# A change to a kernel

A Trainium2 kernel in Tile for eight cores. Each change is traced through the code before it is run; then its result is given, and at the end why.

## The reference

~~~python
import numpy as np
import jax
import jax.numpy as jnp
def _softmax(x, axis=-1):
    return jax.nn.softmax(x, axis=axis)
def _gelu(x):
    return jax.nn.gelu(x, approximate=True)
def _silu(x):
    return jax.nn.silu(x)
def _sigmoid(x):
    return jax.nn.sigmoid(x)
def _layernorm(x, axis=-1, eps=1e-05):
    m = jnp.mean(x, axis=axis, keepdims=True)
    v = jnp.var(x, axis=axis, keepdims=True)
    return (x - m) / jnp.sqrt(v + eps)
def _scatter_add(tgt, idx, src, axis=0):
    return tgt.at[idx].add(src)
def _segment_sum(src, seg, n):
    return jax.ops.segment_sum(src, seg, n)
kernel_name = 'mk_seq_postln_d1_jaxref_r8_2de4f1'
def setup_float32(seed: int=0):
    np.random.seed(seed)
    _w = jnp.asarray
    def _L0_attn_setup():
        import jax, jax.numpy as jnp
        import numpy as np
        B, S, D = (8, 512, 128)
        H, DK, DV, L = (8, 64, 64, 32)
        key = jax.random.key(0)
        ks = jax.random.split(key, 6)
        x = jax.random.normal(ks[0], (B, S, D), dtype=jnp.float32)
        sd = 1.0 / np.sqrt(D)
        Wq = jax.random.normal(ks[1], (D, H * DK), dtype=jnp.float32) * sd
        Wk = jax.random.normal(ks[2], (D, H * DK), dtype=jnp.float32) * sd
        Wv = jax.random.normal(ks[3], (D, H * DV), dtype=jnp.float32) * sd
        betas = jax.random.normal(ks[4], (1, H, 1, DV), dtype=jnp.float32)
        Wo = jax.random.normal(ks[5], (H * DV, D), dtype=jnp.float32) * (1.0 / np.sqrt(H * DV))
        return {'x': x, 'Wq': Wq, 'Wk': Wk, 'Wv': Wv, 'betas': betas, 'Wo': Wo}
    _L0_attn_in = _L0_attn_setup()
    def _L0_ffn_setup():
        import jax, jax.numpy as jnp
        import numpy as np
        B, S, H, F, E = (4, 256, 128, 512, 8)
        key = jax.random.key(0)
        ks = jax.random.split(key, 8)
        s = 1.0 / np.sqrt(H)
        sf = 1.0 / np.sqrt(F)
        return {'x': jax.random.normal(ks[0], (B, S, H), jnp.float32), 'wr': jax.random.uniform(ks[1], (H, E), jnp.float32, -s, s), 'br': jax.random.uniform(ks[2], (E,), jnp.float32, -s, s), 'w1': jax.random.uniform(ks[3], (E, H, F), jnp.float32, -s, s), 'b1': jax.random.uniform(ks[4], (E, F), jnp.float32, -s, s), 'w2': jax.random.uniform(ks[5], (E, F, H), jnp.float32, -sf, sf), 'b2': jax.random.uniform(ks[6], (E, H), jnp.float32, -sf, sf)}
    _L0_ffn_in = _L0_ffn_setup()
    _d = {'L0_attn_x': _L0_attn_in['x'], 'L0_attn_Wq': _L0_attn_in['Wq'], 'L0_attn_Wk': _L0_attn_in['Wk'], 'L0_attn_Wv': _L0_attn_in['Wv'], 'L0_attn_betas': _L0_attn_in['betas'], 'L0_attn_Wo': _L0_attn_in['Wo'], 'L0_ffn_wr': _L0_ffn_in['wr'], 'L0_ffn_br': _L0_ffn_in['br'], 'L0_ffn_w1': _L0_ffn_in['w1'], 'L0_ffn_b1': _L0_ffn_in['b1'], 'L0_ffn_w2': _L0_ffn_in['w2'], 'L0_ffn_b2': _L0_ffn_in['b2']}
    _x0 = _d['L0_attn_x']
    _d['L0_attn_x'] = jax.random.normal(jax.random.fold_in(jax.random.key(0), 1), (1, 2048, 128), dtype=_x0.dtype)
    del _x0
    return _d
def reference_float32(L0_attn_x, L0_attn_Wq, L0_attn_Wk, L0_attn_Wv, L0_attn_betas, L0_attn_Wo, L0_ffn_wr, L0_ffn_br, L0_ffn_w1, L0_ffn_b1, L0_ffn_w2, L0_ffn_b2):
    def _L0_attn_ref(x, Wq, Wk, Wv, betas, Wo):
        import jax, jax.numpy as jnp
        import numpy as np
        B, S, D = (8, 512, 128)
        H, DK, DV, L = (8, 64, 64, 32)
        b, s, d = x.shape
        n_seq = s // L
        xs = x.reshape(b, n_seq, L, d)
        def proj(W, dh):
            p = xs @ W
            return p.reshape(b, n_seq, L, H, dh).transpose(1, 0, 3, 2, 4)
        q = proj(Wq, DK)
        k = proj(Wk, DK)
        v = proj(Wv, DV)
        scale = 1.0 / np.sqrt(DK)
        gate = jax.nn.sigmoid(betas)
        mem0 = jnp.zeros((b, H, DK, DV), dtype=x.dtype)
        z0 = jnp.ones((b, H, DK, 1), dtype=x.dtype) / DK
        def step(carry, inp):
            mem, z = carry
            q_s, k_s, v_s = inp
            sq = jax.nn.elu(q_s) + 1.0
            att_mem = sq @ mem / (sq @ z)
            sk = jax.nn.elu(k_s) + 1.0
            mem = mem + jnp.einsum('bhlk,bhlv->bhkv', sk, v_s)
            z = z + sk.sum(axis=-2, keepdims=True).transpose(0, 1, 3, 2)
            att_dot = jax.nn.softmax(jnp.einsum('bhik,bhjk->bhij', q_s, k_s) * scale, axis=-1)
            att = att_dot @ v_s
            att = gate * att_mem + (1.0 - gate) * att
            return ((mem, z), att)
        _, outs = jax.lax.scan(step, (mem0, z0), (q, k, v))
        out = outs.transpose(1, 0, 3, 2, 4).reshape(b, s, H * DV)
        return out @ Wo
    def _L0_ffn_ref(x, wr, br, w1, b1, w2, b2):
        import jax, jax.numpy as jnp
        import numpy as np
        B, S, H, F, E = (4, 256, 128, 512, 8)
        scores = jnp.einsum('bsh,he->bse', x, wr) + br
        expert_id = jnp.argmax(scores, axis=-1)
        h = jnp.einsum('bsh,ehf->ebsf', x, w1) + b1[:, None, None, :]
        h = jax.nn.gelu(h, approximate=False)
        y = jnp.einsum('ebsf,efh->ebsh', h, w2) + b2[:, None, None, :]
        one_hot = jax.nn.one_hot(expert_id, E, dtype=x.dtype)
        out = jnp.einsum('ebsh,bse->bsh', y, one_hot)
        return out
    x = L0_attn_x
    x = _layernorm(x + _L0_attn_ref(x, L0_attn_Wq, L0_attn_Wk, L0_attn_Wv, L0_attn_betas, L0_attn_Wo), axis=-1)
    x = _layernorm(x + _L0_ffn_ref(x, L0_ffn_wr, L0_ffn_br, L0_ffn_w1, L0_ffn_b1, L0_ffn_w2, L0_ffn_b2), axis=-1)
    return x
_drawn_inputs = setup_float32
def setup_float32(seed=0):
    import zlib
    import numpy as np
    out = dict(_drawn_inputs(seed))
    spreads = {}
    factors = {'L0_ffn_b1': 3.144}
    for name, (base, spread) in spreads.items():
        noise = np.random.default_rng([zlib.crc32(name.encode()), seed]).standard_normal(out[name].shape)
        drawn = base * np.exp(spread * noise) if base else spread * noise
        out[name] = jnp.asarray(drawn.astype(out[name].dtype))
    for name, factor in factors.items():
        out[name] = (out[name] * factor).astype(out[name].dtype)
    return out
def setup_inputs():
    return {k: jnp.asarray(v).astype(jnp.bfloat16) for k, v in setup_float32(0).items()}
def reference(**inputs):
    out = reference_float32(**{k: v.astype(jnp.float32) for k, v in inputs.items()})
    return jax.tree.map(lambda v: v.astype(jnp.bfloat16), out)
~~~

## The kernel

This version passes the check below. Parts that the changes do not touch are left out, as marked.

~~~python
import numpy as np
import ml_dtypes
import concourse.bass as bass
from concourse import mybir
BF = mybir.dt.bfloat16
F32 = mybir.dt.float32
U32 = mybir.dt.uint32
AF = mybir.ActivationFunctionType
ALU = mybir.AluOpType
AX = mybir.AxisListType
def input_shard_spec():
    return {"L0_attn_x": (None, ("core_a", "core_b", "hbm"), None)}
CAP = 64
def _consts():
    p = np.arange(128)
    ident = np.eye(128, dtype=np.float32)
    cen = np.concatenate([ident - 1.0 / 128.0, np.zeros((128, 8), np.float32), np.full((128, 4), 1.0 / 128.0, np.float32)], axis=1)
    p4 = 4.0 ** np.arange(8)
# ... lines 19 to 25 stand in the diff
    z0[:, :, 64] = 1.0 / 64.0
    win = np.zeros((128, 15, 128), np.float32)
    win[:, 8:] = ident[:, None, :]
    bf = ml_dtypes.bfloat16
    misc = np.concatenate([cen, z0.reshape(128, 260), small, lower], axis=1)
    return misc.astype(bf), stab.astype(bf), blk.astype(bf), win.reshape(128, 1920).astype(bf)
def kernel(tc, ins, outs):
    nc = tc.nc
    x, out = ins["L0_attn_x"], outs[0]
    c_misc, c_k, c_blk, c_win = _consts()
    d_misc = nc.inline_tensor(c_misc, name="cst_misc")
    d_k = nc.inline_tensor(c_k, name="cst_k")
    d_blk = nc.inline_tensor(c_blk, name="cst_blk")
    d_win = nc.inline_tensor(c_win, name="cst_win")
    PE = nc.tensor
    V = nc.vector
    S = nc.scalar
    G = nc.gpsimd
    SY = nc.sync
    with tc.sbuf_pool(name="sb", bufs=1) as sb, tc.psum_pool(name="ps", bufs=1) as ps, tc.manual_schedule():
        PS = ps.tile([128, 4096], F32, offset=0, name="PS")
        def R(b, c0, n):
            return PS[:, b * 512 + c0:b * 512 + c0 + n]
        def RB(b, c0, n):
            return R(b, c0, n // 2).bitcast(BF)
        def R2(b, c0, n):
            return PS[:, b * 512:b * 512 + 1024].rearrange("p (r f) -> p r f", r=2)[:, :, c0:c0 + n]
        def T(shape, name, dt=BF):
            return sb.tile(shape, dt, name=name)
        def T2(shape, name, dt=BF):
            return [sb.tile(shape, dt, name=f"{name}{t}") for t in range(2)]
        xt = T([128, 2, 128], "xt")
        wq = T([128, 512], "wq")
        wk = T([128, 512], "wk")
        wv = T([128, 512], "wv")
        wo = T([128, 4, 128], "wo")
        bet = T([128, 4], "bet")
        wr = T([128, 8], "wr")
        brb = T([128, 8], "brb")
        w1 = T([128, 8, 512], "w1")
        w2 = T([128, 8, 512], "w2")
        b1p = T([128, 512], "b1p")
        b2p = T([128, 128], "b2p")
        idt = T([128, 128], "idt")
        misc = T([128, 560], "misc")
        stab = T([128, 512], "stab")
        blk = T([128, 512], "blk")
        dg = T([128, 8, 128], "dg")
        ident = idt[:]
        cen = misc[:, 0:128]
        cmat = misc[:, 0:136]
        z0 = misc[:, 140:400]
# ... lines 78 to 84 stand in the diff
        S.dma_start(out=wv[:], in_=ins["L0_attn_Wv"][:, :])
        SY.dma_start(out=wq[:], in_=ins["L0_attn_Wq"][:, :])
        SY.dma_start(out=bet[:], in_=ins["L0_attn_betas"][0, :, 0, :].rearrange("(c r) d -> (r d) c", r=2))
        SY.dma_start(out=wo[:], in_=ins["L0_attn_Wo"][:, :].rearrange("(c p) f -> p c f", p=128))
        SY.dma_start(out=wr[:], in_=ins["L0_ffn_wr"][:, :])
        SY.dma_start(out=misc[:], in_=d_misc[:, :])
        S.preload_act_table_set("natural_log_exp_and_others")
        inv = T([128, 128], "inv")
        zer = T([128, 260], "zer")
        vg = T2([128, 8, 65], "vg")
        V.memset(inv[:], 1.0 / 128.0)
        ones = T([128, 128], "ones")
        V.memset(ones[:], 1.0)
        V.memset(zer[:], 0.0)
        for t in range(2):
            V.memset(vg[t][:, :, 64:65], 1.0)
        G.memset(idt[:], 0.0)
        G.affine_select(out=idt[:], in_=idt[:], pattern=[[-1, 128]], compare_op=ALU.not_equal, fill=1.0, base=0, channel_multiplier=1)
        pid = G.partition_id()
        G.dma_start(out=dg[:].rearrange("p a b -> p (a b)"), in_=d_win[:, bass.ds(pid * 128, 1024)])
        G.memset(b1p[:], 0.0)
        G.memset(b2p[:], 0.0)
        G.memset(blk[:], 0.0)
        SY.dma_start(out=stab[:], in_=d_k[:, :])
        SY.dma_start(out=blk[0:8, :], in_=d_blk[:, :])
        SY.dma_start(out=brb[:], in_=ins["L0_ffn_br"][:].partition_broadcast(128))
        SY.dma_start(out=b1p[0:8, :], in_=ins["L0_ffn_b1"][:, :])
        SY.dma_start(out=b2p[0:8, :], in_=ins["L0_ffn_b2"][:, :])
        w1d = ins["L0_ffn_w1"][:, :, :].rearrange("e d f -> d e f")
        w2d = ins["L0_ffn_w2"][:, :, :].rearrange("e (p c) h -> p e (c h)", c=4)
        ones4 = ones[:].unsqueeze(1).to_broadcast([128, 4, 128])
# ... lines 116 to 118 left out
        def warm(b, c0, k):
            for _ in range(k):
                PE.matmul(R(b, c0, 252).rearrange("p (a f) -> p a f", a=2), inv[:], ones[:, 0:126].unsqueeze(1).to_broadcast([128, 2, 126]), start=False, stop=False, skip_group_check=True)
        def addone(b):
            PE.matmul(R(b, 0, 512).rearrange("p (a f) -> p a f", a=4), inv[:], ones4, start=True, stop=False, skip_group_check=True)
        TK = [slice(0, 128), slice(128, 256)]
        def f4(ap):
            return ap.rearrange("p (a f) -> p a f", a=4)
        fill(7, 2)
        addone(2)
        addone(3)
        for t in range(2):
            PE.transpose(RB(0, 64 * t, 128), xt[:, t, :], ident)
        xT = T([128, 256], "xT")
        V.tensor_copy(xT[:], RB(0, 0, 256))
        sk = T2([128, 512], "sk")
        ek = T2([128, 512], "ek")
        for t in range(2):
            PE.matmul(R(2 + t, 0, 512), xT[:, TK[t]], wk[:], start=False, stop=True, skip_group_check=True)
        for t in range(2):
            PE.matmul(R(4 + t, 0, 512), xT[:, TK[t]], wv[:], start=True, stop=True)
        def v3(t):
            return R(4 + t, 0, 512).rearrange("p (h d) -> p h d", h=8)
        for t in range(2):
            S.activation(ek[t][:], R(2 + t, 0, 512), AF.Exp, bias=-1.0)
            V.scalar_tensor_tensor(sk[t][:], ek[t][:], 1.0, R(2 + t, 0, 512), ALU.min, ALU.max)
        for t in range(2):
            S.activation(vg[t][:, :, 0:64], v3(t), AF.Copy)
        kT = T2([128, 4, 128], "kT")
        qT = T2([128, 4, 128], "qT")
        eq = T2([128, 4, 128], "eq")
        sqT = T2([128, 4, 128], "sqT")
        def proj_k(t):
# ... lines 152 to 171 stand in the diff
        copy_q(0)
        exp_q(0)
        gt2 = T([128, 2, 4], "gt2", F32)
        gate = gt2[:, 0]
        gat1 = gt2[:, 1]
        clo = T([128, 8], "clo")
        woT = T([128, 4, 128], "woT")
        wof = T([128, 4, 128], "wof", F32)
        wsm = T([128, 4, 9], "wsm", F32)
        woat = T([128, 2, 4, 136], "woat")
        wolt = T([128, 2, 4, 8], "wolt")
        grt = T([128, 2, 4, 8], "grt", F32)
        woa = [woat[:, 0], woat[:, 1]]
        wol = [wolt[:, 0], wolt[:, 1]]
        def gates():
            S.activation(gate, bet[:], AF.Exp, scale=-1.0)
        def gates2(i):
            if i == 0:
                V.tensor_scalar(gate, gate, 1.0, None, ALU.add)
            elif i == 1:
                V.reciprocal(gate, gate)
            else:
                V.tensor_scalar(gat1, gate, -1.0, 1.0, ALU.mult, ALU.add)
        def wo_tr():
            for c in range(4):
                PE.transpose(RB(7, 64 * c, 128), wo[:, c, :], ident)
        def wr_mm():
            PE.matmul(R(6, 260, 8), cen, wr[:], start=True, stop=True)
        def wr_hi():
            V.tensor_copy(misc[:, 128:136], R(6, 260, 8))
        def wr_lo():
            V.tensor_tensor(clo[:], R(6, 260, 8), misc[:, 128:136], ALU.subtract)
        def wo_copy():
            S.activation(woT[:], RB(7, 0, 512).rearrange("p (a f) -> p a f", a=4), AF.Copy)
        def wo_mul():
            for c in range(4):
                o = R(6, 272 + c * 16, 9)
                PE.matmul(o, woT[:, c, :], misc[:, 128:137], start=True, stop=False, skip_group_check=True)
                PE.matmul(o[:, 0:8], woT[:, c, :], clo[:], start=False, stop=True, skip_group_check=True)
        def wo_f():
            S.activation(wsm[:], R(6, 272, 64).rearrange("p (a f) -> p a f", a=4)[:, :, 0:9], AF.Copy)
        def wo_gate():
            G.tensor_tensor(wof[:], wo[:], wsm[:, :, 8:9].to_broadcast([128, 4, 128]), ALU.subtract)
            G.tensor_tensor(woa[1][:, :, 0:128], wof[:], gat1.unsqueeze(2).to_broadcast([128, 4, 128]), ALU.mult)
            for k in range(2):
                G.tensor_tensor(grt[:, k], wsm[:, :, 0:8], gt2[:, k].unsqueeze(2).to_broadcast([128, 4, 8]), ALU.mult)
            G.tensor_copy(woat[:, :, :, 128:136], grt[:])
            G.tensor_tensor(wolt[:], grt[:], woat[:, :, :, 128:136], ALU.subtract)
            G.tensor_tensor(woa[0][:, :, 0:128], wof[:], gate.unsqueeze(2).to_broadcast([128, 4, 128]), ALU.mult)
        def hs(h):
            return slice(64 * (h % 2), 64 * (h % 2) + 64)
        def tot():
            for h in range(8):
                f = 65 * (h // 2)
                for t in range(2):
                    PE.matmul(R(6, f, 65)[hs(h), :], sk[t][:, h * 64:h * 64 + 64], vg[t][:, h, :], start=(t == 0), stop=(t == 1))
        def tot0():
            for h in range(8):
                PE.matmul(R(7, 65 * (h // 2), 65)[hs(h), :], sk[0][:, h * 64:h * 64 + 64], vg[0][:, h, :], start=True, stop=True)
        tb = T2([128, 130], "tb")
        t0b = T([128, 4, 65], "t0b")
        every = T2([128, 8, 130], "every")
        fin = T2([128, 128], "fin")
        allo = T2([64, 8, 2, 128], "allo")
        def scores(t):
            for pr in range(4):
                for s in range(4):
                    for par in range(2):
                        r = slice(64 * par, 64 * par + 64)
# ... lines 241 to 247 stand in the diff
                    pr = h // 2
                    PE.matmul(R(sbk[t][pr // 2], 195 * (pr % 2) + 65 * (s - 1), 65)[hs(h), :], sk[t][0:32 * s, h * 64:h * 64 + 64], vg[t][0:32 * s, h, :], start=True, stop=True)
        def copy_states(t, half, e):
            o = stb[t][:, 2 * half:2 * half + 2].rearrange("p a s f -> p (a s f)")
            i = R(sbk[t][half], 0, 390)
            if e == "A":
                S.activation(o, i, AF.Copy)
            else:
                V.tensor_copy(o, i)
        mx = T2([128, 2, 4], "mx", F32)
        sd = T2([128, 2, 4, 32], "sd", F32)
        P = T2([128, 2, 4, 32], "P")
        Pn = T2([128, 2, 4, 32], "Pn")
        PT = T2([128, 2, 4, 32], "PT")
        sm = T2([128, 2, 4], "sm", F32)
        def sm_max(t):
            v = R2(4, 128 * t, 128).rearrange("p r (a k) -> p r a k", a=4)
            V.tensor_reduce(mx[t][:], v, AX.X, ALU.max)
        def sm_sub(t):
            v = R2(4, 128 * t, 128).rearrange("p r (a k) -> p r a k", a=4)
            V.tensor_tensor(sd[t][:], v, mx[t][:].unsqueeze(3).to_broadcast([128, 2, 4, 32]), ALU.subtract)
        def sm_exp(t):
            S.activation(P[t][:], sd[t][:], AF.Exp, scale=0.125)
        def sm_sum(t):
            V.tensor_reduce(sm[t][:], P[t][:], AX.X, ALU.add)
        def sm_rec(t):
            V.reciprocal(sm[t][:], sm[t][:])
        def sm_mul(t, e):
            e.tensor_tensor(Pn[t][:], P[t][:], sm[t][:].unsqueeze(3).to_broadcast([128, 2, 4, 32]), ALU.mult)
# ... lines 277 to 293 stand in the diff
            b0, b1 = nbk[t]
            v = PS[:].rearrange("p (b f) -> p b f", b=8)[:, b0:b1 + 1:b1 - b0, 0:260]
            return v.rearrange("p r (a k) -> p r a k", a=4)
        def mem_local(t):
            for par in range(2):
                r = slice(64 * par, 64 * par + 64)
                if t == 0:
                    PE.matmul(nv(t, par)[0:32, :], sqT[t][r, 0, 0:32], zer[r, :], start=True, stop=False, skip_group_check=True)
                else:
                    for pr in range(4):
                        PE.matmul(nv(t, par, 65 * pr, 65), sqT[t][r, pr, :], t0b[r, pr, :], start=(pr == 0), stop=False, skip_group_check=True)
            for pr in range(4):
                for s in (1, 2, 3):
                    for par in range(2):
                        r = slice(64 * par, 64 * par + 64)
                        q0 = slice(32 * s, 32 * s + 32)
                        PE.matmul(nv(t, par, 65 * pr, 65)[q0, :], sqT[t][r, pr, q0], stb[t][r, pr, s - 1, :], start=(t == 0 and pr == 0), stop=False, skip_group_check=True)
# ... lines 311 to 327 stand in the diff
        jk = T2([128, 128], "jk")
        var = T2([128, 1], "var", F32)
        rstd = T2([128, 1], "rstd", F32)
        lg = T2([128, 8], "lg", F32)
# ... lines 332 to 341 stand in the diff
        def att_rec(t):
            v = nv2(t)
            V.reciprocal(rm[t][:], v[:, :, :, 64])
        def att_mul(t):
# ... lines 346 to 352 stand in the diff
            PE.matmul(r[:, 128:136], xT[:, TK[t]], clo[:], start=False, stop=False, skip_group_check=True)
        def proj_w(t, k, last):
            for c in range(4):
# ... lines 356 to 370 stand in the diff
                V.tensor_copy(o, p)
        def n1_sq(t):
            S.activation(jk[t][:], rp(t)[:, 0:128], AF.Square, scale=float(128 ** -0.5), accum_out=var[t][:])
        def n1_rs(t):
            S.activation(var[t][:], var[t][:], AF.Ln, bias=1e-5)
            S.activation(rstd[t][:], var[t][:], AF.Exp, scale=-0.5)
        def n1_x(t):
            S.activation(x1[t][:], rp(t)[:, 0:128], AF.Copy, scale=rstd[t][:])
        def rd_lg(t):
            V.scalar_tensor_tensor(lg[t][:], rp(t)[:, 128:136], rstd[t][:, 0:1], brb[:], ALU.mult, ALU.add)
        def rd_max(t):
# ... lines 382 to 413 stand in the diff
        def copy_xm(i, e):
            o, p = xm[:, 4 * i:4 * i + 4, :].rearrange("p a f -> p (a f)"), R(4 + i, 0, 256)
            if e == "A":
                S.activation(o, p, AF.Copy)
            else:
                V.tensor_copy(o, p)
        def d_tr(t):
            for c in range(4):
                PE.transpose(RB(6, 256 * t + 64 * c, 128), D[t][:, 128 * c:128 * c + 128], ident)
        def copy_DT(t):
            V.tensor_copy(DT[t][:], f4(RB(6, 256 * t, 512)))
        w1v = w1[:].rearrange("p e (f c) -> p e c f", c=4)
        b1v = b1p[:].rearrange("p (f c) -> p c f", c=4)
        w2v = w2[:].rearrange("p e (c h) -> p e c h", c=4)
        g = T([128, 4, 512], "g")
        hbk = (2, 3, 1, 0)
        def up_b(fc):
            PE.matmul(R(hbk[fc], 0, 512), b1v[:, fc, :], blk[:], start=True, stop=False, skip_group_check=True)
        def up(fc):
            for e in range(8):
                PE.matmul(R(hbk[fc], 64 * e, 64), w1v[:, e, fc, :], xm[:, e, :], start=False, stop=(e == 7), skip_group_check=True)
        def gelu(fc):
            S.activation(g[:, fc, :], R(hbk[fc], 0, 512), AF.Gelu)
        def yv(pr):
            return R(4 + pr // 2, 128 * (pr % 2), 128)
        def down_b():
            for pr in range(4):
                PE.matmul(yv(pr), blk[:, 128 * pr:128 * pr + 128], b2p[:], start=(pr % 2 == 0), stop=False, skip_group_check=True)
        def down(fc):
            for e in range(8):
                PE.matmul(yv(e // 2)[hs(e), :], g[:, fc, 64 * e:64 * e + 64], w2v[:, e, fc, :], start=False, stop=(fc == 3), skip_group_check=True)
        ym = T([128, 4, 128], "ym")
        def copy_y(i, e):
            o, p = ym[:, 2 * i:2 * i + 2, :].rearrange("p a f -> p (a f)"), R(4 + i, 0, 256)
            if e == "A":
                S.activation(o, p, AF.Copy)
            else:
                V.tensor_copy(o, p)
        def rs(t):
            return R(7 if t == 0 else hbk[0], 0, 128)
        def res(t):
            PE.matmul(rs(t), ident, x1[t][:], start=True, stop=False, skip_group_check=True)
        def unsort(t, i):
            for c in (2 * i, 2 * i + 1):
                PE.matmul(rs(t), DT[t][:, c, :], ym[:, c, :], start=False, stop=(c == 3), skip_group_check=True)
# ... lines 459 to 491 stand in the diff
        r2 = T2([128, 1], "r2", F32)
        def n2_st(t):
            V.bn_stats(st6[t][:], rs(t))
            V.bn_aggr(mv[t][:], st6[t][:])
        def n2_rs(t):
            S.activation(lv[t][:], mv[t][:, 1:2], AF.Ln, bias=1e-5)
            S.activation(r2[t][:], lv[t][:], AF.Exp, scale=-0.5)
        def n2_out(t):
            V.tensor_scalar(fin[t][:], rs(t), mv[t][:, 0:1], r2[t][:, 0:1], ALU.subtract, ALU.mult)
        with tc.collective(replica_groups=[list(range(8))], shared_outs=[every[0][:], every[1][:], allo[0][:], allo[1][:]], sems=4) as cc:
            def gather(t):
                inc = cc.remote_dma_broadcast_einops(allo[t][:], fin[t][:], remote_sem=cc.sems[2 + t], repeat="R (p u) f -> S p R u f", sizes={"u": 2})
                cc.wait_inc(cc.sems[2 + t], inc, acquire=[allo[t][:]])
            def store(t):
                SY.dma_start(out=out[0].rearrange("(r t p u) f -> p t r (u f)", r=8, t=2, p=64)[:, t], in_=allo[t][:].rearrange("p r u f -> p r (u f)"))
            wo_tr()
            gates()
            tot()
            for i in range(2):
                tbi = V.tensor_copy(tb[i][:], R(6, 130 * i, 130))
                inc = cc.remote_dma_broadcast_einops(every[i][:], tb[i][:], remote_sem=cc.sems[i], repeat="R p f -> S p R f")
                cc.wait_inc(cc.sems[i], inc, acquire=[every[i][:]])
            for di in (SY.dma_start(out=w1[:, 0:4], in_=w1d[:, 0:4]),
                       SY.dma_start(out=w1[:, 4:8], in_=w1d[:, 4:8]),
                       SY.dma_start(out=w2[:, 0:4], in_=w2d[:, 0:4]),
# ... lines 517 to 612 stand in the diff
            up_b(1)
            rd_max(1)
            route(0)
# ... lines 616 to 626 stand in the diff
            route(1)
            copy_xm(0, "A")
            copy_xm(1, "V")
            d_tr(1)
            res(0)
            overflow()
            up(0)
            gelu(0)
            down_b()
# ... lines 636 to 659 stand in the diff
            n2_out(0)
            gather(0)
            n2_rs(1)
            n2_out(1)
            gather(1)
            store(0)
            store(1)
~~~

## The check

Each version is built for the chip and then run in the instruction-level simulator with its race detector on. The run must end, and the outputs must be finite and agree with the reference within bounds. A version can fail by a data race, a semaphore race, a deadlock, NaN or inf, wrong values, a read of memory that it has not written, or a refusal by the build. The simulator fills memory that was never written with NaN and refuses most reads of bytes that still belong to an earlier tile. Tile gives a tile its slot at its first write; tiles of one tag take their slots in the order in which the code first writes them, while other ready work may be reordered; a deadlock over slots is found when the kernel is built. The race detector takes semaphore waits and drains, with what follows from them, as order. Queue order serves between TensorE's matmuls and transposes, except in the row-tile case below; on another engine it does not order a compute instruction's write after an earlier compute instruction's read, whatever the distance. It also counts as data races, when nothing orders them, two engines on one PSUM bank and 32-partition quadrant, reads included; two matmuls from different row tiles of one tiling mode into one bank and quadrant; and two Pool instructions in which different Q7 cores both read or both write the same 16 partitions, the cores being counted from each operand's start partition. A wait on an engine's compute instruction covers its earlier compute instructions. Most reads of SBUF or PSUM bytes last written under another tensor's name are refused, padding included.

## Change 1, to the kernel above

~~~diff
--- before.py
+++ after.py
@@ -19,7 +19,7 @@
     slots = (128.0 + np.arange(64))[None, :] * p4[:, None]
     slots[:, CAP:] = -1.0
     stab = np.broadcast_to(slots.reshape(1, 512), (128, 512))
-    small = np.broadcast_to(np.concatenate([np.arange(8.0), p4, 128.0 * p4, CAP * p4])[None, :], (128, 32))
+    small = np.broadcast_to(np.concatenate([np.arange(8.0), p4, np.full(16, 128.0)])[None, :], (128, 32))
     lower = np.where(p[:, None] < p[None, :], 1.0, 0.0)
     blk = np.where(np.arange(8)[:, None] == np.arange(512)[None, :] // 64, 1.0, 0.0)
     z0 = np.zeros((128, 4, 65), np.float32)
@@ -78,7 +78,6 @@
         iota = misc[:, 400:408]
         p4 = misc[:, 408:416]
         base = misc[:, 416:424]
-        lim = misc[0:1, 424:432]
         lower = misc[:, 432:560]
         SY.dma_start(out=xt[:], in_=x[0].rearrange("(t p) f -> p t f", p=128))
         S.dma_start(out=wk[:], in_=ins["L0_attn_Wk"][:, :])
@@ -152,20 +151,20 @@
             for pr in range(4):
                 PE.matmul(R(1, pr * 128, 128), wk[:, pr * 128:pr * 128 + 128], xT[:, TK[t]], start=True, stop=True)
         def proj_q(t):
-            addone(0)
+            addone(t)
             for pr in range(4):
-                PE.matmul(R(0, pr * 128, 128), wq[:, pr * 128:pr * 128 + 128], xT[:, TK[t]], start=False, stop=(pr == 3), skip_group_check=True)
+                PE.matmul(R(t, pr * 128, 128), wq[:, pr * 128:pr * 128 + 128], xT[:, TK[t]], start=False, stop=(pr == 3), skip_group_check=True)
         def copy_k(t):
             if t == 0:
                 V.tensor_copy(kT[t][:], f4(R(1, 0, 512)))
             else:
                 S.activation(kT[t][:], f4(R(1, 0, 512)), AF.Copy)
         def copy_q(t):
-            S.activation(qT[t][:], f4(R(0, 0, 512)), AF.Copy, bias=-1.0)
+            S.activation(qT[t][:], f4(R(t, 0, 512)), AF.Copy, bias=-1.0)
         def exp_q(t):
-            S.activation(eq[t][:], f4(R(0, 0, 512)), AF.Exp, bias=-1.0)
+            S.activation(eq[t][:], f4(R(t, 0, 512)), AF.Exp, bias=-1.0)
         def sq(t):
-            V.scalar_tensor_tensor(sqT[t][:], eq[t][:], 1.0, f4(R(0, 0, 512)), ALU.min, ALU.max)
+            V.scalar_tensor_tensor(sqT[t][:], eq[t][:], 1.0, f4(R(t, 0, 512)), ALU.min, ALU.max)
         proj_k(0)
         proj_q(0)
         copy_k(0)
@@ -241,7 +240,7 @@
                         q0 = slice(32 * s, 32 * s + 32)
                         PE.matmul(R(4 + par, 128 * t + 32 * pr, 32)[q0, :], qT[t][r, pr, q0], kT[t][r, pr, q0], start=True, stop=True)
         stb = T2([128, 4, 3, 65], "stb")
-        sbk = ((2, 3), (1, 6))
+        sbk = ((2, 3), (0, 0))
         def states(t, half):
             for s in (3, 2, 1):
                 for h in range(4 * half, 4 * half + 4):
@@ -277,17 +276,21 @@
         def sm_tr(t):
             V.transpose(PT[t][:].rearrange("p r a k -> p (r a k)"), Pn[t][:].rearrange("p r a k -> p (r a k)"))
         asT = T2([128, 4, 4, 32], "asT")
-        abk = ((4, 5, 7, 1), (2, 3, 1, 0))
+        abk = ((2, 3, 4, 5), (2, 3, 4, 5))
         def seg_att(t):
             for h in range(8):
                 for s in range(4):
                     r = slice(32 * s, 32 * s + 32)
                     PE.matmul(R(abk[t][s], 32 * (h // 2), 32)[hs(h), :], vg[t][r, h, 0:64], PT[t][r, h % 2, h // 2, :], start=True, stop=True)
-        def copy_as(t, s0, n):
+        def copy_as(t, s0, n, e):
             b = abk[t][s0]
             i = PS[:, b * 512:(b + n) * 512].rearrange("p (s f) -> p s f", s=n)[:, :, 0:128]
-            S.activation(asT[t][:, :, s0:s0 + n].rearrange("p c s q -> p s c q"), i.rearrange("p s (c q) -> p s c q", c=4), AF.Copy)
-        nbk = ((2, 3), (4, 5))
+            o, i = asT[t][:, :, s0:s0 + n].rearrange("p c s q -> p s c q"), i.rearrange("p s (c q) -> p s c q", c=4)
+            if e == "A":
+                S.activation(o, i, AF.Copy)
+            else:
+                V.tensor_copy(o, i)
+        nbk = ((2, 3), (6, 7))
         def nv(t, par, c0=0, n=260):
             return R(nbk[t][par], c0, n)
         def nv2(t):
@@ -311,17 +314,17 @@
         mp = T2([128, 2, 65], "mp")
         mbk = (6, 7)
         def copy_mp(i):
-            V.tensor_copy(mp[i][:].rearrange("p a f -> p (a f)"), R(mbk[i], 0, 130))
+            V.tensor_copy(mp[i][:].rearrange("p a f -> p (a f)"), R(mbk[i], 260 * i, 130))
         def prior(i):
-            o = R(mbk[i], 0, 130)
+            o = R(mbk[i], 260 * i, 130)
             PE.matmul(o, ident, z0[:, 0:130], start=True, stop=False)
             for r8 in range(8):
                 PE.matmul(o, dg[:, 7 - r8, :], every[i][:, r8, :], start=False, stop=(r8 == 7))
-        def mem_prior(t):
-            for pr in range(4):
+        def mem_prior(t, i):
+            for pr in (2 * i, 2 * i + 1):
                 for par in range(2):
                     r = slice(64 * par, 64 * par + 64)
-                    PE.matmul(nv(t, par, 65 * pr, 65), sqT[t][r, pr, :], mp[pr // 2][r, pr % 2, :], start=False, stop=(pr == 3), skip_group_check=True)
+                    PE.matmul(nv(t, par, 65 * pr, 65), sqT[t][r, pr, :], mp[i][r, pr % 2, :], start=False, stop=(pr == 3), skip_group_check=True)
         att = T2([128, 4, 2, 64], "att")
         rm = T2([128, 2, 4], "rm", F32)
         am = T2([128, 4, 128], "am")
@@ -332,10 +335,10 @@
         x1 = T2([128, 128], "x1")
         m8 = T2([128, 8], "m8", F32)
         i8 = T2([128, 8], "i8", U32)
-        fi = T2([128, 1], "fi", F32)
         D = T2([128, 512], "D")
         DT = T2([128, 4, 128], "DT")
-        ohs = T2([128, 8], "ohs")
+        oh = T2([128, 8], "oh")
+        ow = T2([128, 8], "ow")
         junk = T2([128, 8], "junk", F32)
         slot = T2([128, 1], "slot", F32)
         xm = T([128, 8, 64], "xm")
@@ -346,7 +349,7 @@
             v = nv2(t)
             V.tensor_tensor(att[t][:].rearrange("p a r d -> p r a d"), v[:, :, :, 0:64], rm[t][:].unsqueeze(3).to_broadcast([128, 2, 4, 64]), ALU.mult)
         def rp(t):
-            return R(7 if t == 0 else 6, 0, 136)
+            return R(1 if t == 0 else 6, 0, 136)
         def proj_x(t):
             r = rp(t)
             PE.matmul(r, xT[:, TK[t]], cmat, start=True, stop=False, skip_group_check=True)
@@ -356,15 +359,11 @@
                 a = asT[t][:, c].rearrange("p s q -> p (s q)") if k == 1 else am[t][:, c, :]
                 PE.matmul(rp(t), a, woa[k][:, c, :], start=False, stop=False, skip_group_check=True)
                 PE.matmul(rp(t)[:, 128:136], a, wol[k][:, c, :], start=False, stop=(last and c == 3), skip_group_check=True)
-        tbk = ((2, 2), (4, 5))
         def att_tr(t):
             for c in range(4):
-                PE.transpose(RB(tbk[t][c // 2], 64 * (c % 2 if t else c), 128), att[t][:, c].rearrange("p b d -> p (b d)"), ident)
-        def copy_am(t, i, e):
-            if t == 0:
-                o, p = am[t][:], RB(2, 0, 512).rearrange("p (a f) -> p a f", a=4)
-            else:
-                o, p = am[t][:, 2 * i:2 * i + 2], RB(tbk[t][i], 0, 256).rearrange("p (a f) -> p a f", a=2)
+                PE.transpose(RB(0, 256 * t + 64 * c, 128), att[t][:, c].rearrange("p b d -> p (b d)"), ident)
+        def copy_am(t, i, n, e):
+            o, p = am[t][:, i:i + n], RB(0, 256 * t + 64 * i, 128 * n).rearrange("p (a f) -> p a f", a=n)
             if e == "A":
                 S.activation(o, p, AF.Copy)
             else:
@@ -382,32 +381,28 @@
             V.max(m8[t][:], lg[t][:])
         def rd_idx(t):
             V.max_index(i8[t][:], m8[t][:], lg[t][:])
-        def rd_fi(t):
-            V.tensor_copy(fi[t][:], i8[t][:, 0:1])
-        def rd_ohs(t):
-            V.scalar_tensor_tensor(ohs[t][:], iota, fi[t][:, 0:1], p4, ALU.is_equal, ALU.mult)
+        def rd_oh(t):
+            V.tensor_tensor(oh[t][:], iota, i8[t][:, 0:1].to_broadcast([128, 8]), ALU.is_equal)
+        def rd_ow(t):
+            V.tensor_tensor(ow[t][:], oh[t][:], p4, ALU.mult)
         def rank(t):
             o = R(7, 256 + 8 * t, 8)
             PE.matmul(o, ident, base, start=True, stop=False, skip_group_check=True)
             if t == 1:
-                PE.matmul(o, ones[:], ohs[0][:], start=False, stop=False, skip_group_check=True)
-            PE.matmul(o, lower, ohs[t][:], start=False, stop=True, skip_group_check=True)
+                PE.matmul(o, ones[:], oh[0][:], start=False, stop=False, skip_group_check=True)
+            PE.matmul(o, lower, oh[t][:], start=False, stop=True, skip_group_check=True)
         def rd_slot(t):
-            V.scalar_tensor_tensor(junk[t][:], iota, fi[t][:, 0:1], R(7, 256 + 8 * t, 8), ALU.is_equal, ALU.mult, accum_out=slot[t][:])
+            V.scalar_tensor_tensor(junk[t][:], ow[t][:], 1.0, R(7, 256 + 8 * t, 8), ALU.mult, ALU.mult, accum_out=slot[t][:])
         def rd_D(t, sl):
             V.tensor_scalar(D[t][:], stab[:], sl[t][:, 0:1], None, ALU.is_equal)
         def count():
             for t in range(2):
-                PE.matmul(R(7, 272, 8), ones[:], ohs[t][:], start=(t == 0), stop=(t == 1), skip_group_check=True)
-        over = T([1, 8], "over", F32)
-        nover = T([1, 1], "nover", F32)
+                PE.matmul(R(7, 272, 8), ones[:], oh[t][:], start=(t == 0), stop=(t == 1), skip_group_check=True)
         flag = T([1, 1], "flag", mybir.dt.int32)
         def overflow():
-            V.tensor_tensor(over[:], R(7, 272, 8)[0:1, :], lim, ALU.is_gt)
-            V.tensor_reduce(nover[:], over[:], AX.X, ALU.add)
-            V.tensor_copy(flag[:], nover[:])
+            V.tensor_reduce(flag[:], R(7, 272, 8)[0:1, :], AX.X, ALU.max)
         def load_flag():
-            return nc.values_load(flag[:], engines=(mybir.EngineType.PE, mybir.EngineType.DVE, mybir.EngineType.Activation), min_val=0, max_val=8)
+            return nc.values_load(flag[:], engines=(mybir.EngineType.PE, mybir.EngineType.DVE, mybir.EngineType.Activation), min_val=0, max_val=256)
         def route(t):
             for i in range(2):
                 PE.matmul(R(4 + i, 0, 256), x1[t][:], D[t][:, 256 * i:256 * i + 256], start=(t == 0), stop=(t == 1), skip_group_check=True)
@@ -459,33 +454,43 @@
         pw = T2([128, 1], "pw", F32)
         slk = T2([128, 1], "slk", F32)
         okk = T2([128, 1], "okk", F32)
+        xmk = T([128, 8, 64], "xmk")
+        Dk = T2([128, 512], "Dk")
+        DTk = T2([128, 4, 128], "DTk")
+        gk = T([128, 512], "gk")
+        ymk = T([128, 4, 128], "ymk")
         def extra(k):
             for t in range(2):
-                V.scalar_tensor_tensor(junk[t][:], iota, fi[t][:, 0:1], p4, ALU.is_equal, ALU.mult, accum_out=pw[t][:])
+                V.scalar_tensor_tensor(junk[t][:], oh[t][:], 1.0, p4, ALU.mult, ALU.mult, accum_out=pw[t][:])
                 V.scalar_tensor_tensor(slk[t][:], pw[t][:], float(-CAP * k), slot[t][:], ALU.mult, ALU.add)
                 V.scalar_tensor_tensor(okk[t][:], pw[t][:], 128.0, slk[t][:], ALU.mult, ALU.is_le)
                 V.tensor_tensor(slk[t][:], slk[t][:], okk[t][:], ALU.mult)
-                rd_D(t, slk)
-                route(t)
-            copy_xm(0, "A")
-            copy_xm(1, "V")
+                V.tensor_scalar(Dk[t][:], stab[:], slk[t][:, 0:1], None, ALU.is_equal)
+                PE.matmul(R(3, 0, 512), x1[t][:], Dk[t][:], start=(t == 0), stop=(t == 1), skip_group_check=True)
+                for c in range(4):
+                    PE.transpose(RB(6, 256 * t + 64 * c, 128), Dk[t][:, 128 * c:128 * c + 128], ident)
+            S.activation(xmk[:].rearrange("p a f -> p (a f)"), R(3, 0, 512), AF.Copy)
             for t in range(2):
-                d_tr(t)
-            for t in range(2):
-                copy_DT(t)
-            down_b()
+                V.tensor_copy(DTk[t][:], f4(RB(6, 256 * t, 512)))
+            for pr in range(4):
+                PE.matmul(R(3, 128 * pr, 128), blk[:, 128 * pr:128 * pr + 128], b2p[:], start=(pr == 0), stop=False, skip_group_check=True)
             for fc in range(4):
-                b = (3, 1, 0, 6)[fc]
+                b = fc % 2
                 PE.matmul(R(b, 0, 512), b1v[:, fc, :], blk[:], start=True, stop=False, skip_group_check=True)
                 for e in range(8):
-                    PE.matmul(R(b, 64 * e, 64), w1v[:, e, fc, :], xm[:, e, :], start=False, stop=(e == 7), skip_group_check=True)
-                S.activation(g[:, fc, :], R(b, 0, 512), AF.Gelu)
-                down(fc)
-            copy_y(0, "A")
-            copy_y(1, "V")
+                    PE.matmul(R(b, 64 * e, 64), w1v[:, e, fc, :], xmk[:, e, :], start=False, stop=(e == 7), skip_group_check=True)
+                S.activation(gk[:], R(b, 0, 512), AF.Gelu)
+                for e in range(8):
+                    PE.matmul(R(3, 128 * (e // 2), 128)[hs(e), :], gk[:, 64 * e:64 * e + 64], w2v[:, e, fc, :], start=False, stop=(fc == 3), skip_group_check=True)
+            V.tensor_copy(ymk[:].rearrange("p a f -> p (a f)"), R(3, 0, 512))
             for t in range(2):
-                for i in range(2):
-                    unsort(t, i)
+                for c in range(4):
+                    PE.matmul(rs(t), DTk[t][:, c, :], ymk[:, c, :], start=False, stop=False, skip_group_check=True)
+        def extras(flagv, k=1):
+            if k < 256 // CAP:
+                with tc.If(flagv > CAP * k, preferred_fallthrough_block=False):
+                    extra(k)
+                    extras(flagv, k + 1)
         st6 = T2([128, 6], "st6", F32)
         mv = T2([128, 2], "mv", F32)
         lv = T2([128, 1], "lv", F32)
@@ -517,96 +522,90 @@
                        SY.dma_start(out=w2[:, 4:8], in_=w2d[:, 4:8])):
                 tc.add_manual_dep(di.ins, tbi.ins.name, mybir.DependencyInfo(mybir.DependencyClass.Sync, mybir.DependencyReason.DATA), reason="after exchange")
             proj_k(1)
+            wr_mm()
             scores(0)
+            wr_hi()
             sm_max(0)
-            wr_mm()
+            wr_lo()
+            wo_copy()
+            copy_k(1)
             states(0, 0)
-            wr_hi()
-            states(0, 1)
-            wo_copy()
             sm_sub(0)
-            tot0()
-            copy_k(1)
-            wr_lo()
+            wo_mul()
             gates2(0)
             sm_exp(0)
+            states(0, 1)
             sq(0)
-            wo_mul()
+            wo_f()
             copy_states(0, 0, "A")
             proj_q(1)
             copy_states(0, 1, "A")
             gates2(1)
             sm_sum(0)
-            wo_f()
             gates2(2)
             wo_gate()
-            S.activation(t0b[:], f4(R(7, 0, 260)), AF.Copy)
+            tot0()
             sm_rec(0)
-            copy_q(1)
             prior(0)
-            sm_mul(0, V)
             exp_q(1)
-            mem_local(0)
-            sm_tr(0)
             prior(1)
             copy_mp(0)
+            copy_q(1)
+            sm_mul(0, V)
+            mem_local(0)
+            copy_mp(1)
+            sm_tr(0)
+            S.activation(t0b[:], f4(R(7, 0, 260)), AF.Copy)
+            mem_prior(0, 0)
+            mem_prior(0, 1)
+            states(1, 0)
+            copy_states(1, 0, "A")
+            sq(1)
             scores(1)
-            copy_mp(1)
             sm_max(1)
-            states(1, 0)
-            mem_prior(0)
+            states(1, 1)
+            att_rec(0)
             sm_sub(1)
-            att_rec(0)
-            copy_states(1, 0, "A")
+            copy_states(1, 1, "A")
+            mem_local(1)
+            mem_prior(1, 0)
+            mem_prior(1, 1)
             sm_exp(1)
-            states(1, 1)
             att_mul(0)
-            seg_att(0)
-            copy_states(1, 1, "A")
-            copy_as(0, 0, 2)
-            copy_as(0, 2, 1)
-            copy_as(0, 3, 1)
-            sq(1)
-            warm(3, 260, 3)
-            att_tr(0)
-            warm(3, 260, 1)
-            copy_am(0, 0, "A")
             sm_sum(1)
             sm_rec(1)
+            sm_mul(1, G)
+            att_rec(1)
+            seg_att(0)
+            att_tr(0)
+            copy_as(0, 0, 4, "A")
+            copy_am(0, 0, 4, "A")
+            att_mul(1)
             proj_x(0)
             proj_w(0, 1, False)
-            sm_mul(1, G)
-            mem_local(1)
-            mem_prior(1)
-            att_rec(1)
             proj_w(0, 0, True)
-            att_mul(1)
-            n1_sq(0)
             sm_tr(1)
-            warm(4, 260, 1)
             att_tr(1)
             seg_att(1)
+            n1_sq(0)
+            copy_am(1, 0, 4, "A")
+            proj_x(1)
+            copy_as(1, 0, 2, "A")
+            copy_as(1, 2, 2, "V")
+            proj_w(1, 0, False)
+            proj_w(1, 1, True)
             n1_rs(0)
             rd_lg(0)
+            rd_max(0)
             n1_x(0)
-            rd_max(0)
-            copy_am(1, 0, "A")
-            copy_am(1, 1, "A")
-            copy_as(1, 0, 2)
             rd_idx(0)
-            copy_as(1, 2, 1)
-            copy_as(1, 3, 1)
-            proj_x(1)
-            warm(6, 140, 2)
-            rd_fi(0)
-            proj_w(1, 0, False)
-            rd_ohs(0)
+            rd_oh(0)
             rank(0)
+            rd_ow(0)
             rd_slot(0)
-            proj_w(1, 1, True)
-            rd_D(0, slot)
             n1_sq(1)
             n1_rs(1)
+            rd_D(0, slot)
             rd_lg(1)
             n1_x(1)
             up_b(0)
@@ -616,11 +615,11 @@
             up_b(2)
             up_b(3)
             rd_idx(1)
-            rd_fi(1)
-            rd_ohs(1)
+            rd_oh(1)
             S.preload_act_table_set("gelu_and_others")
             d_tr(0)
             rank(1)
+            rd_ow(1)
             rd_slot(1)
             rd_D(1, slot)
             count()
@@ -636,24 +635,21 @@
             for fc in range(1, 4):
                 up(fc)
                 gelu(fc)
-            S.preload_act_table_set("natural_log_exp_and_others")
             copy_DT(0)
             copy_DT(1)
             flagv = load_flag()
             res(1)
-            for fc in range(4):
+            for fc in range(3):
                 down(fc)
+            extras(flagv)
+            down(3)
             copy_y(0, "A")
+            S.preload_act_table_set("natural_log_exp_and_others")
             copy_y(1, "V")
             unsort(0, 0)
             unsort(1, 0)
             unsort(0, 1)
             unsort(1, 1)
-            with tc.If(flagv > 0):
-                S.preload_act_table_set("gelu_and_others")
-                for k in range(1, 256 // CAP):
-                    extra(k)
-                S.preload_act_table_set("natural_log_exp_and_others")
             n2_st(0)
             n2_st(1)
             n2_rs(0)
~~~

### Trace

1. Hunks in order.
- Constants: `small` becomes iota, p4, sixteen 128.0; `lim` goes.
- q: `proj_q`, `copy_q`, `exp_q`, `sq` use bank t, not 0.
- `sbk[1]` (0,0); `abk` (2,3,4,5) for both t; `copy_as` gains an engine; `nbk[1]` (6,7).
- `prior`, `copy_mp`: column 260*i; `mem_prior` split by i.
- Tiles `oh`, `ow` replace `fi`, `ohs`. `rp(0)` moves to bank 1. `att_tr`, `copy_am` use bank 0, column 256*t.
- Routing: `rd_oh`, `rd_ow`, unweighted rank, `overflow` as one max reduce, `max_val=256`.
- `extra` gets its own tiles and banks 3, 6, 0, 1; nested `extras`.
- Main order rewritten, `warm` calls dropped; `extras` now sits between `down(2)` and `down(3)`.

2. Constant widths. 136+4+260 = 400; `small` is 8+8+16 = 32, so `lower` still starts at 432. `base` = misc[:,416:424] is 128. No remaining line names `lim`, `fi`, `ohs`, `over` or `tbk`.

3. Banks 0 and 1 in the q phase. `proj_k(1)` fills bank 1, and `addone(1)` would destroy it. Does `copy_k(1)` come earlier? It stands before `sm_sub(0)`, well ahead of `proj_q(1)`. Then `exp_q(1)`, `copy_q(1)`, `sq(1)` read bank 1, and only later does `proj_x(0)` start there. `copy_q(1)` on Scalar and `sq(1)` on Vector both read bank 1, and `sq(1)` needs only `eq[1]`, which `exp_q(1)` finished earlier. The Trainium skill (PSUM) counts read against read as a collision. Tile serialises any same-bank pair of two engines within one tensor, and `PS` is one tensor. The kernel already leans on that: `rd_lg(t)` and `n1_x(t)` read one bank from two engines with no data edge.

4. Bank 0. `sq(0)` is the last q reader. `states(1,0)` writes columns 0–389, `copy_states(1,0,"A")` reads them, `states(1,1)` rewrites them, `copy_states(1,1,"A")` reads. Each copy precedes the next overwrite in code order. `att_tr(0)` then takes columns 0–255 and `att_tr(1)` 256–511 (128 bf16 = 64 fp32 each). `copy_am(t,0,4)` reads `RB(0,256t,512)`, exactly those. `up_b(3)` starts in bank 0 after `copy_am(1,…)`.

5. Banks 6 and 7 early. `tot` fills bank 6 columns 0–259, copied to `tb`; `wr_mm` uses 260–267, read by `wr_hi` and `wr_lo` before `wo_mul`, whose 272–335 are read by `wo_f` before `prior(0)`. In bank 7, `wo_copy` reads before `tot0` overwrites 0–259. `prior(1)` starts at 260 while `tot0` data is still unread: does `start=True` harm it? The skill's PSUM page says it clears bits and not data, and every `tot0` matmul is complete. The t0b copy therefore reads valid numbers. Columns 260–389 of bank 7 match `copy_mp(1)`.

6. Memory read-out. `mem_local(0)` opens banks 2 and 3 after both `copy_states(0,…)`. Quadrant 0 is opened by `zer`, quadrants 1–3 by pr 0; pr 1–3 find bits clear and overwrite; `mem_prior(0,0)` covers pr 0,1 with mp[0], `(0,1)` pr 2,3 with mp[1]. `mem_local(1)` opens banks 6 and 7 at pr 0 with `t0b`, after `copy_mp(0)`, `copy_mp(1)` and the t0b copy. `nv2(1)` slices 6:8:1, two banks. Row tiles: par 0 always goes to bank 6 and par 1 to bank 7, so no bank mixes them.

7. `seg_att`. Row tile 32s goes to bank 2+s, for s = 0, 1, 3 banks 2, 3, 5; no two row tiles share a bank. Bank 4 held `scores(1)` with rows 0–63, now rows 64–95: `sm_max(1)` and `sm_sub(1)` read between, so the write waits on Vector, which waited on those matmuls. Banks 2 and 3 are freed by `att_rec(0)` and `att_mul(0)`. `seg_att(1)` follows `copy_as(0,0,4,"A")`; for t=1 the two copies read banks 2–3 and 4–5 on different engines, so there is no shared bank. Columns 0–127 are written on both halves through `hs(h)`.

8. Projection. `rp(0)` in bank 1, `rp(1)` in bank 6 after `att_mul(1)`. The t=1 order is k=0 with last False, then k=1 with last True. `woa`, `wol` come from `wo_gate`, after `gates2(2)` and `wo_f`. `up_b(2)` starts bank 1 after `n1_x(0)` and `rd_lg(0)`; `d_tr(0)` enters bank 6 after `n1_x(1)`.

9. Routing numbers. rank = 128 + earlier tokens of the same expert, t=1 adding all of oh[0]. slot = 4^e(128+r), matching `stab` (128+j)4^e, j<64, exact in bf16. r=64 gives 192·4^e = 48·4^(e+1), no match; r=255 gives 383·4^e = 95.75·4^(e+1), below the next expert's 128. The largest, 383·16384, is under 2^23. Operands of `rd_oh`: bf16 iota and uint32 index broadcast with step 0. The skill's VectorE page says integers are converted to fp32, exact here. `rd_slot` has one PSUM input.

10. `overflow`: max over eight fp32 counts in bank 7, partition 0, to int32. A max accumulates nothing, so a low-precision accumulation check should not apply; whether the builder objects to fp32 in and int32 out is not stated. Counts are integers up to 256, within `max_val`. `res(0)` started bank 7 at columns 0–127 earlier; it clears bits, while columns 272–279 keep their data.

11. `extras`. Live then: banks 4, 5 (y open), 7 and 2 (residuals). `extra` uses 3, 6, 0, 1, freed by the gelus and `copy_DT`. `res(1)` precedes it, so unsort accumulates onto set bits. Bank 3 goes xmk, then bias at pr 0, then down, with `S.activation(xmk…)` and `tensor_copy(ymk…)` between. Private tiles spare `g`, `D`, `DT`, `ym`, still needed by `down(3)` and unsort. For k=1, `slk` = slot − 64·4^e, kept only if at least 128·4^e; others become 0, absent from `stab`. Ranks 64k and up exist exactly when count > 64k, so the nested tests suffice. Only PE, DVE and Activation work inside, the engines of `values_load`. The gelu table is still active, because the log/exp preload moved behind it. The keyword `preferred_fallthrough_block` is outside what can be settled here.

12. Weighing. No bank is overwritten before its last reader in code order, and no new name is read before it is written. Riskiest is bank 7 shared by `tot0` and `prior(1)`; it closes on `260 * i` and on `start` clearing only bits. Residual doubt lies in builder acceptance of the mixed-dtype compare, the int32 reduce and the nested If. The forecast is a pass.

Verdict before the run: it passes the check (chance of passing: 77 in 100).

### Result

The version passed the check.

## Why change 1 passed

A near version gave wrong values:

~~~text
AssertionError: relative error 2.220441e-02 > 2e-2
assert 0.022204414532682227 < 0.02
~~~

From that version to this one:

~~~diff
--- before.py
+++ after.py
@@ -315,7 +315,7 @@
         mbk = (6, 7)
         def copy_mp(i):
-            V.tensor_copy(mp[i][:].rearrange("p a f -> p (a f)"), R(mbk[i], 0, 130))
+            V.tensor_copy(mp[i][:].rearrange("p a f -> p (a f)"), R(mbk[i], 260 * i, 130))
         def prior(i):
-            o = R(mbk[i], 0, 130)
+            o = R(mbk[i], 260 * i, 130)
             PE.matmul(o, ident, z0[:, 0:130], start=True, stop=False)
             for r8 in range(8):
~~~

The easiest place to break is bank 7. `tot0()` writes the first tile's sums to columns 0–259. The new order issues `prior(1)` before `S.activation(t0b[:], f4(R(7, 0, 260)), AF.Copy)` reads them. `o = R(mbk[i], 260 * i, 130)` puts `prior(1)` in columns 260–389, and `copy_mp` reads the same place. `prior(1)` opens with `start=True`. By the PSUM page that clears bits, not data, so columns 0–259 survive.

The near version differs only in these two columns. With `R(mbk[i], 0, 130)`, `prior(1)` overwrites columns 0–129, which are pr 0 and 1, heads 0–3. `t0b` then takes there the prior state of pr 2 and 3, which is what `every[1]` carries, in place of the first tile's sums. `mem_local(1)` uses it and `mem_prior(1, 0)` adds the right prior from `mp[0]`, so for the second tile heads 0–3 gain the prior of heads 4–7 and lose the tile-0 sums. The accesses are ordered, so no race is reported. The message is only `relative error 2.220441e-02 > 2e-2`; it names no buffer, and the overwrite follows from the code.

In the kernel before the change, column 0 was safe because the `t0b` copy stood ahead of `prior(1)`. The rule here comes from the code: the last reader must precede an overwrite.

On a chip. No chip run of this version is shown, and a pass in the simulator leaves that open.

The trace in hindsight. The forecast was right. Step 5 decided it: it asked what `prior(1)` does to unread `tot0` data and closed it on columns 260 up and on `start` clearing bits only; step 12 named the same place.

One range is off in step 5: "whose 272–335 are read by `wo_f`". The slice `0:9` of each 16-column group ends at 272 + 48 + 8 = 328. The conclusion is untouched. Step 11 also counts `D` among the tiles still needed by `down(3)` and unsort: `D` is last read by `route` and `d_tr`, before `extras`, and `ym` is first written after `extras`, so only `g` and `DT` hold values that must survive it. That conclusion too is untouched.

The result settles the doubts left open in steps 10 to 12: the build accepted the uint32 compare, the int32 max reduce, the nested `tc.If` and `preferred_fallthrough_block`. Whether this input enters the `extras` arms is not shown.

To carry over. When a reorder moves a PSUM copy-out behind a later matmul group in the same bank, check that the group's columns miss the unread ones: `start=True` spares data outside its output, but correctly ordered writes still replace values inside it without any race.
